# A change to a kernel

A Trainium2 kernel in raw Bass. Each change is traced through the code before it is run; then its result is given, and at the end why.

## The inputs

The reference program's inputs, by name, type and shape:

~~~text
x: float32 [4, 512, 256]
ctx_1024: float32 [4, 512, 256]
L0_ffn_rms_w: float32 [256]
L0_ffn_gate_w: float32 [8, 256]
L0_ffn_W1: float32 [8, 256, 1024]
L0_ffn_b1: float32 [8, 1024]
L0_ffn_W2: float32 [8, 1024, 256]
L0_ffn_b2: float32 [8, 256]
L1_xattn_Wq: float32 [256, 256]
L1_xattn_bq: float32 [256]
L1_xattn_Wk: float32 [256, 256]
L1_xattn_bk: float32 [256]
L1_xattn_Wv: float32 [256, 256]
L1_xattn_bv: float32 [256]
L1_xattn_Wo: float32 [256, 256]
L1_xattn_bo: float32 [256]
L1_ffn_gate_w: float32 [256, 8]
L1_ffn_w1: float32 [8, 256, 1024]
L1_ffn_w2: float32 [8, 1024, 256]
~~~

## The kernel

This version passes the check below. Parts that the changes do not touch are left out, as marked.

~~~python
from contextlib import ExitStack
import concourse.bass as bass
from concourse import mybir
ALU = mybir.AluOpType
ACT = mybir.ActivationFunctionType
AX = mybir.AxisListType
F32 = mybir.dt.float32
F32R = mybir.dt.float32r
BF16 = mybir.dt.bfloat16
I32 = mybir.dt.int32
U32 = mybir.dt.uint32
P = 128
B, T, D = 4, 512, 256
H, HD = 16, 16
E, F = 8, 1024
NT = B * T // P
TB = T // P
DC = D // P
FC = F // P
HG = 4
NG = H // HG
SLOTS = B * NG
STEPS = SLOTS * TB
VW = 32
PAIR = 2
HALF_P = P // 2
QK_ROWS = 3 * HD
BIAS_ROWS = 4
MAX_ROWS = 2 * PAIR
AHEAD = 8
SEL_TILES = B * T // P + E - 1
# ... lines 32 to 38 left out
        self.eng, self.sem, self.n = eng, sem, 0
# ... lines 40 to 55 left out
    for _ in range(3):
# ... lines 57 to 59 left out
class Memory:
# ... lines 61 to 67 stand in the diff
        for n in range(n_pieces.get(job[0], 1)):
            pieces.setdefault((t, pos), []).append((job, n))
            if n + 1 < n_pieces.get(job[0], 1):
                t, pos = (t, 1) if pos == 0 else (t + 1, 0)
        ended.setdefault((t, pos), []).append(job)
    for s in range(SLOTS):
        put(("m", s), 4 * s - 4)
    if layer == 0:
        first = [("q", 0), ("q", 1)]
        q_at = {i: (-6, -4)[i % 2] if i < 4 else 16 * (i // 2) - (26, 22)[i % 2] for i in range(2, 2 * B)}
# ... lines 78 to 91 stand in the diff
        for b in range(B):
# ... lines 93 to 99 left out
    steps = range(-AHEAD, STEPS + 12)
    index = {}
    for job in first + [job for t in steps for pos in range(2) for job, n in pieces.get((t, pos), []) if n == 0]:
        index[job] = len(index)
# ... lines 104 to 109 left out
        for half in range(2):
# ... lines 111 to 115 left out
def attention(nc, m, layer, dram):
    first, pieces, ended, steps, index, q_at = attention_schedule(layer)
# ... lines 118 to 120 left out
    M_ROWS = QK_ROWS + n_bias
    S_ROWS = M_ROWS + MAX_ROWS
    NV = 2 if layer == 0 else B
    with ExitStack() as ctx:
        def sb(name, shape, dt):
            return ctx.enter_context(nc.sbuf_tensor(f"a{layer}_{name}", shape, dt))
        def sem(name):
            return m.ctx.enter_context(nc.semaphore(f"a{layer}_{name}"))
        ka = sb("ka", [P, 2, NG, PAIR, T], F32R)
# ... lines 130 to 138 stand in the diff
        neg_max = sb("neg_max", [P, 2, TB, 2, 2, PAIR], F32R)
# ... lines 140 to 145 left out
        rstd = sb("rstd", [P, NT], F32)
# ... lines 147 to 152 stand in the diff
            sin_t = sb("sin_t", [P, T], F32)
            turn_a = sb("turn_a", [P, 2, DC, 2 * P], F32)
# ... lines 155 to 177 stand in the diff
        xn_ready = sem("xn_ready")
        misc_full = sem("misc_full")
        misc_free = sem("misc_free")
# ... lines 181 to 186 left out
        v_ready = sem("v_ready")
        pv_done = sem("pv_done")
# ... lines 189 to 191 left out
        pool_chain = sem("pool_chain")
# ... lines 193 to 200 stand in the diff
        channels = "(c p) t -> p c t"
# ... lines 202 to 207 stand in the diff
        def store_keys(eng, b):
            for r, part in enumerate((0, 0, 1)):
                eng.dma_start(k_scr[b, r].rearrange(channels, p=P), kst[:, part].bitcast(F32)).then_inc(k_stored if b else k_first, 16)
# ... lines 211 to 219 left out
        def split_keys(eng, chain, b):
            keys_free(eng, b)
            chain.link(eng.tensor_copy(kst[:, 0], kf[:]))
            eng.tensor_tensor(kst[:, 1], kf[:], kst[:, 0].bitcast(F32), ALU.subtract).then_inc(k_ready, 1)
        def rotated_keys(eng, chain, b):
            eng.wait_ge(ctx_in[b % 2], 16 * n_ctx * (b // 2 + 1))
            if b:
                eng.wait_ge(k_ready, b)
            eng.tensor_tensor(kf[:], ctx_t[:, b % 2], cos_t[:].unsqueeze(1).to_broadcast([P, DC, T]), ALU.mult)
            eng.tensor_tensor(kf2[:, 0], ctx_t[:, b % 2, 1], sin_t[:], ALU.mult)
            chain.link(eng.tensor_tensor(kf2[:, 1], ctx_t[:, b % 2, 0], sin_t[:], ALU.mult))
            eng.tensor_tensor(kf[:, 0], kf[:, 0], kf2[:, 0], ALU.subtract)
            chain.link(eng.tensor_tensor(kf[:, 1], kf[:, 1], kf2[:, 1], ALU.add))
            split_keys(eng, chain, b)
        def split_queries(eng, chain, i):
# ... lines 235 to 249 left out
            eng.tensor_tensor(qst[:, j, 1], q, qst[:, j, 0].bitcast(F32), ALU.subtract).then_inc(q_ready, 1)
        with nc.Block() as block:
# ... lines 252 to 288 stand in the diff
                    if b >= 2:
                        sp.wait_ge(st_full, 8 * (s - 2 * NG + 1))
                    for par in range(2):
                        rows = slice(par * HALF_P + M_ROWS, par * HALF_P + S_ROWS)
                        sp.dma_start(qa[rows, b % 2, g].bitcast(F32),
                                     max_t[MAX_ROWS * par:MAX_ROWS * (par + 1), s % 2].bitcast(F32).unsqueeze(1).to_broadcast([MAX_ROWS, PAIR, T])).then_inc(max_in[s % 2], 16)
                if layer == 0:
# ... lines 296 to 298 left out
                    sp.dma_start(cos_t[:], dram["cos_t"]).then_inc(consts_in, 16)
                    sp.dma_start(sin_t[:], dram["sin_t"]).then_inc(consts_in, 16)
                    sp.dma_start(ctx_v[:, 0], dram["ctx"][0].rearrange("p (j d) -> p j d", j=TB)).then_inc(ctx_in[0], 16)
                    for b in range(1, B):
# ... lines 303 to 329 stand in the diff
                        for part in range(2):
# ... lines 331 to 336 left out
            def _(pool):
# ... lines 338 to 352 left out
                def queries(i):
                    split_queries(pool, chain, i)
                    if i >= 2:
# ... lines 356 to 394 stand in the diff
                            if t == max(16 * b - 33, -AHEAD):
# ... lines 396 to 398 left out
                    for pos in range(2):
# ... lines 400 to 409 stand in the diff
                                pool.wait_ge(misc_free, index[job] + 1)
                                xs = x[:, TB * b:TB * (b + 1), g * HG * HD:(g + 1) * HG * HD]
                                pool.tensor_tensor(xs, xs, att[:, s % 2], ALU.add).then_inc(att_added, 1)
                    if layer == 1:
# ... lines 414 to 419 stand in the diff
            def _(pe):
                def job_m(job, n):
# ... lines 422 to 427 left out
                def job_o(job, n):
                    s = job[1]
                    pe.wait_ge(out_copied, s + 1)
                    for qt in range(TB):
                        ins = pe.transpose(misc[:, qt * P:(qt + 1) * P], out_sb[:, s % 2, qt * P:(qt + 1) * P], m.ident[:])
# ... lines 433 to 461 stand in the diff
                    for qt in range(TB):
                        ins = pe.transpose(misc[:, qt * P:(qt + 1) * P], att[:, qt, c * P:(c + 1) * P], m.ident[:])
                    return ins
                def job_a(job, jj):
                    _, b, half = job
                    qt = 2 * half + jj
                    pe.wait_ge(misc_free, index["at", b, 1] + 1)
# ... lines 469 to 479 stand in the diff
                        ins.then_inc(misc_full, 1)
                def take_unit(kind, n):
                    at = place[kind, n]
# ... lines 483 to 486 left out
                def maxima_scores(n):
# ... lines 488 to 490 left out
                    p, qt = w // TB, w % TB
# ... lines 492 to 498 stand in the diff
                        ins = pe.matmul(to[:, par], qa[rows, b % 2, g, p, qt * P:(qt + 1) * P], ka[rows, b % 2, g, p], start=True, stop=True)
# ... lines 500 to 513 left out
                def weigh(t, half):
# ... lines 515 to 518 left out
                    cols = slice(half * T // 2, (half + 1) * T // 2)
# ... lines 520 to 526 stand in the diff
                                pe.wait_ge(out_copied, s)
# ... lines 528 to 530 left out
                    if half == 1:
# ... lines 532 to 541 stand in the diff
                        scores(2 * t + half)
# ... lines 543 to 547 left out
            def _(act):
                def act_job(job):
                    if job[0] in ("o", "a"):
                        return
                    act.wait_ge(misc_full, index[job] + 1)
                    if job[0] == "m":
                        s = job[1]
                        if s >= 2:
# ... lines 556 to 588 stand in the diff
                        k = 2 * i + j
                        to, of = xn[:, i % 2, j], x[:, k]
                        if layer == 0:
# ... lines 592 to 605 stand in the diff
                            normed(i)
# ... lines 607 to 622 left out
            def _(dve):
                chain = Counter(dve, dve_chain)
                def added(b):
                    dve.wait_ge(x_in[b], 16)
                    y = probs[:].rearrange("p a h t -> p (a h t)")
                    for i in range(TB * b, TB * (b + 1)):
                        ins = dve.scalar_tensor_tensor(x[:, i], y[:, D * i:D * (i + 1)], m.score[:, i:i + 1], x[:, i], ALU.mult, ALU.add)
                    chain.link(ins)
                def tile_stats(b0, b1):
                    tiles = range(TB * b0, TB * b1)
                    cols = slice(TB * b0, TB * b1)
                    for i in tiles:
                        if layer == 0:
                            dve.wait_ge(x_in[i // TB], 16)
                        ins = dve.bn_stats(stats[:, i], x[:, i])
                    chain.link(ins)
                    for i in tiles:
                        ins = dve.bn_aggr(mv[:, i], stats[:, i])
                    chain.link(ins)
                    rsqrt(dve, chain, rstd[:, cols], mv[:, cols, 1], [z[:, cols] for z in tmp], 1.0, LN_EPS)
                    dve.scalar_tensor_tensor(neg_mean[:, cols], mv[:, cols, 0], -1.0, rstd[:, cols], ALU.mult, ALU.mult).then_inc(stats_done, 1)
# ... lines 644 to 683 left out
                if layer == 0:
                    dve.wait_ge(consts_in, 16 * n_const)
# ... lines 686 to 700 stand in the diff
        def sem(name):
            return m.ctx.enter_context(nc.semaphore(f"e0_{name}"))
        x = m.x
        xn = sb("xn", [P, NT, D], F32)
        xnt = sb("xnt", [P, 4, DC, 2, P], F32)
# ... lines 706 to 709 left out
        steps = sb("steps", [P, NT], F32)
        before = sb("before", [P, E, E], F32)
# ... lines 712 to 744 left out
        high = sb("high", [P, SEL_TILES], F32)
# ... lines 746 to 750 left out
        xs = sb("xs", [P, 2, D], F32)
# ... lines 752 to 757 stand in the diff
        xl_ready = sem("xl_ready")
        xt_full = sem("xt_full")
        xt_copied = sem("xt_copied")
# ... lines 761 to 777 left out
# ... lines 778 to 783 stand in the diff
        with nc.Block() as block:
            @block.sync
            def _(sp):
                for dst, src in consts:
                    sp.dma_start(dst[:], dram[src]).then_inc(consts_in, 16)
# ... lines 789 to 794 stand in the diff
# ... lines 795 to 799 left out
                        sp.dma_start(wts[:, k, w1_cols:], dram["w0"][bass.ds(e, 1), :, w1_cols:].rearrange("a p f -> (a p) f")).then_inc(w2_in[k], 16)
                turns(sp, n_tiles // 2, turn_of_loop)
                turn_of_loop(n_tiles // 2, range(1))
                for k in range(2):
                    sp.wait_ge(y_stored[k], 16 * ((n_tiles + 1 - k) // 2))
            @block.gpsimd
            def _(pool):
# ... lines 807 to 816 left out
                for n in range(n_tiles):
                    gather(n + 2)
                    pool.wait_ge(y_copied, n + 1)
# ... lines 820 to 830 stand in the diff
# ... lines 831 to 841 left out
            def _(pe):
# ... lines 843 to 849 stand in the diff
                        if r >= 4:
                            pe.wait_ge(xt_copied, r - 3)
# ... lines 852 to 859 left out
                    pe.wait_ge(xt_copied, r - 1)
                    for j in range(2):
                        i = 2 * (r - 2) + j
# ... lines 863 to 870 stand in the diff
                              onehot_b[:, i:i + 1].to_broadcast([P, NT - 1 - i, E]), start=(i == 0), stop=False, skip_group_check=True)
                pe.matmul(m.ps_misc[:, 0:NT * E], upper_b[:], flat, start=False, stop=True, skip_group_check=True)
# ... lines 873 to 879 stand in the diff
                ins.then_inc(table_full, 1)
                def turn(k):
# ... lines 882 to 888 stand in the diff
                def turn_of_loop(it, ks=range(2)):
                    for k in ks:
# ... lines 891 to 906 left out
                        for fc in range(FC):
                            if fc % 4 == 0:
                                pe.wait_ge(hid_ready, 8 * n + 4 + fc)
                            ins = pe.matmul(m.ps_max[:, k, 0:D], hid[:, k, fc], wts[:, k, w1_cols + fc * D:w1_cols + (fc + 1) * D], start=(fc == 0), stop=(fc == FC - 1))
# ... lines 911 to 916 stand in the diff
# ... lines 917 to 997 left out
def moe_top_k(nc, m, dram):
    with ExitStack() as ctx:
        def sb(name, shape, dt):
            return ctx.enter_context(nc.sbuf_tensor(f"e1_{name}", shape, dt))
        def sem(name):
            return m.ctx.enter_context(nc.semaphore(f"e1_{name}"))
# ... lines 1004 to 1009 left out
        xn = sb("xn", [P, NT, D], F32)
        xnt = sb("xnt", [P, 4, 2, DC, P], F32)
# ... lines 1012 to 1023 left out
        rows = sb("rows", [PICKS, 2, T // 2], F32)
# ... lines 1025 to 1028 left out
        first = sb("first", [P, NE], F32)
# ... lines 1030 to 1040 left out
        consts_in = sem("consts_in")
# ... lines 1042 to 1046 left out
        xt_copied = sem("xt_copied")
# ... lines 1048 to 1077 left out
        with nc.Block() as block:
# ... lines 1079 to 1162 left out
                def keep_awake(n):
                    for _ in range(n):
                        pe.matmul(m.ps_st[:, 3, 0:P], m.ident[:], m.ident[:], start=True, stop=True)
# ... lines 1166 to 1235 left out
            def _(dve):
# ... lines 1237 to 1312 left out
                for b in range(B):
# ... lines 1314 to 1317 left out
                    dve.tensor_tensor(x[:, TB * b:TB * (b + 1)], x[:, TB * b:TB * (b + 1)], half_b[:, b % 2], ALU.add).then_inc(out_ready, 1)
# ... lines 1319 to 1324 stand in the diff
    m.ps_ring = ctx.enter_context(nc.psum_tensor("ps_ring", [P, 6, 512], F32))
    m.ps_max = m.ps_ring[:, 0:2]
    m.ps_st = m.ps_ring[:, 2:6]
    m.ps_out = ctx.enter_context(nc.psum_tensor("ps_out", [P, 512], F32))
    m.ps_misc = ctx.enter_context(nc.psum_tensor("ps_misc", [P, 512], F32))
    m.ident_in = ctx.enter_context(nc.semaphore("ident_in"))
    for name, shape in (("q_scr", (B, 3, D, T)), ("k_scr", (B, 3, D, T)),
                        ("ys", (B * T + SEL_TILES * P, D)), ("xl", (B * T, D)), ("acc", (B * T, D))):
        dram[name] = nc.dram_tensor(f"scratch_{name}", shape, F32).ap()
# ... lines 1334 to 1337 left out
        _, stages = setup(nc, ctx, dram)
# ... lines 1339 to 1351 left out
    bias = (scaled[:, None] * np.arange(T, dtype=f)[None]).reshape(NG, PAIR, 2, T).transpose(2, 0, 1, 3).astype(f)
# ... lines 1353 to 1374 left out
def laid_out(np, i):
    chunks = lambda w: np.ascontiguousarray(w.reshape(DC, P, -1).transpose(1, 0, 2))
    ctx = np.asarray(i["ctx_1024"])
    turned = np.arange(D).reshape(H // 2, 2, HD).transpose(2, 1, 0).reshape(D)
    ctx_t = ctx.transpose(0, 2, 1)[:, turned].reshape(B, DC, P, T).transpose(0, 2, 1, 3).reshape(B, P, DC * T)
    tiled = lambda a: np.ascontiguousarray(a.reshape(B, TB, P, D).transpose(0, 2, 1, 3).reshape(B, P, TB * D))
    rep = lambda v: np.ascontiguousarray(np.broadcast_to(v, (P, v.shape[-1])))
# ... lines 1382 to 1387 left out
    return {
# ... lines 1389 to 1392 left out
# ... lines 1393 to 1399 stand in the diff
def kernel(**inputs):
# ... lines 1401 to 1405 left out
    arrays, dram = {}, {}
    for name, a in {**laid_out(np, inputs), **shape_constants(np)}.items():
        arrays[f"in_{name}"] = a
        dram[name] = nc.dram_tensor(f"in_{name}", a.shape, _mybir.dt.from_np(a.dtype), kind="ExternalInput").ap()
    dram["out"] = nc.dram_tensor("out_x", (B, T, D), F32, kind="ExternalOutput").ap()
    program(nc, dram)
    return run(nc, [arrays], core_ids=[0]).results[0]["out_x"]
~~~

## The check

Each version is built for the chip and then run in the instruction-level simulator with its race detector on. The run must end, and the outputs must be finite and agree with the reference within bounds. A version can fail by a data race, a semaphore race, a deadlock, NaN or inf, wrong values, a read of memory that it has not written, or a refusal by the build. The simulator fills memory that was never written with NaN and refuses most reads of bytes that still belong to an earlier tile.

## Change 1, to the kernel above

~~~diff
--- before.py
+++ after.py
@@ -61,7 +61,7 @@
     pass
 def attention_schedule(layer):
     pieces, ended = {}, {}
-    n_pieces = {"k": 2, "v": 2, "a": 2}
+    n_pieces = {"a": 2}
     if layer == 1:
         n_pieces["q"] = 2
     def put(job, t, pos=1):
@@ -78,14 +78,11 @@
         for i, t in q_at.items():
             put(("q", i), t)
     else:
-        first = [("k", 0, 0), ("k", 0, 1), ("v", 0, 0), ("v", 0, 1), ("k", 1, 0), ("k", 1, 1)]
-        first += [("qt", 0), ("qt", 1), ("q", 0), ("q", 1), ("v", 1, 0), ("v", 1, 1), ("k", 2, 0), ("k", 2, 1)]
+        first = [("qt", 0), ("qt", 1), ("q", 0), ("q", 1)]
         q_at = {i: (-7, -5)[i % 2] if i < 4 else 16 * (i // 2) - (30, 26)[i % 2] for i in range(2, 2 * B)}
         for i, t in q_at.items():
             put(("qt", i), t)
             put(("q", i), t + 1, 0)
-        for n, job in enumerate((("v", 2, 0), ("v", 2, 1), ("k", 3, 0), ("k", 3, 1), ("v", 3, 0), ("v", 3, 1))):
-            put(job, (-2, 1, 5, 9, 10, 13)[n], 0)
     for s in range(SLOTS):
         put(("o", s), 4 * s + 7)
     if layer == 1:
@@ -130,9 +127,6 @@
         qa = sb("qa", [P, 2, NG, PAIR, T], F32R)
         probs = sb("probs", [P, 3, HG, T], F32)
         vaug = sb("vaug", [P, NV, TB, H, VW], F32)
-        ctx_t = sb("ctx_t", [P, 2, DC, T], F32)
-        kf = sb("kf", [P, DC, T], F32)
-        kst = sb("kst", [P, 2, DC, T], F32R)
         qx = sb("qx", [P, 2, DC, 2 * P], F32)
         qst = sb("qst", [P, 2, 2, DC, 2 * P], F32R)
         xn = sb("xn", [P, 2, 2, D], F32)
@@ -147,6 +141,9 @@
         neg_mean = sb("neg_mean", [P, NT], F32)
         tmp = [sb(f"tmp{i}", [P, NT], F32) for i in range(2)]
         if layer == 0:
+            ctx_t = sb("ctx_t", [P, 2, DC, T], F32)
+            kf = sb("kf", [P, DC, T], F32)
+            kst = sb("kst", [P, 2, DC, T], F32R)
             ctx_v = sb("ctx_v", [P, 2, TB, D], F32)
             kf2 = sb("kf2", [P, DC, T], F32)
             cos_t = sb("cos_t", [P, T], F32)
@@ -155,23 +152,28 @@
             turn_b = sb("turn_b", [P, 2, DC, 2 * P], F32)
             att = sb("att", [P, 2, TB, HG * HD], F32)
         else:
-            wq, wk, wv, wo = (sb(f"w{c}", [P, DC, D], F32) for c in "qkvo")
-            bqk = sb("bqk", [P, 2, DC], F32)
-            bv = sb("bv", [P, D], F32)
-            bo = sb("bo", [P, D], F32)
+            wq, wv, wo, bqk, ctx_t = m.wq, m.wv, m.wo, m.bqk, m.ctx_t
+            bo = sb("bo_all", [P, D], F32)
+            exp_first = sb("exp_first", [P, 1], F32)
             xnt = sb("xnt", [P, 2, DC, 2 * P], F32)
             att = sb("att", [P, TB, D], F32)
             att_t = sb("att_t", [P, DC, T], F32)
         x_in = [sem(f"x_in{b}") for b in range(B)]
-        consts_in = sem("consts_in")
+        if layer == 0:
+            consts_in = sem("consts_in")
+            ctx_in = [sem(f"ctx_in{i}") for i in range(2)]
+            k_ready = sem("k_ready")
+            k_first = sem("k_first")
+            k_stored = sem("k_stored")
+        else:
+            k_loaded = [[sem(f"k_loaded{i}{part}") for part in range(2)] for i in range(2)]
+            v_full = sem("v_full")
+            bo_full = sem("bo_full")
+            bo_ready = sem("bo_ready")
         rows_in = sem("rows_in")
-        ctx_in = [sem(f"ctx_in{i}") for i in range(2)]
         vaug_set = sem("vaug_set")
-        k_ready = sem("k_ready")
         q_ready = sem("q_ready")
-        k_first = sem("k_first")
         q_first = sem("q_first")
-        k_stored = sem("k_stored")
         q_stored = [sem(f"q_stored{i}") for i in range(2)]
         loaded = [sem(f"loaded{i}") for i in range(2)]
         stats_done = sem("stats_done")
@@ -193,8 +195,8 @@
         x = m.x
         misc = m.ps_misc
         ring = m.ps_ring
-        n_const = 2 if layer == 0 else 7
-        n_ctx = 2 if layer == 0 else 1
+        n_const = 2
+        n_ctx = 2
         n_rows = 6 if layer == 0 else 2
         k_scr = dram["k_scr"]
         q_scr = dram["q_scr"]
@@ -202,6 +204,8 @@
         def unit(kind, n):
             r = 2 * (place[kind, n] % 3)
             return ring[:, r:r + 2]
+        def bank(job):
+            return ring[:, index[job]] if layer == 1 and job in first else misc
         def groups(b, part):
             cut = 1 if b == 0 else 2
             return (0, cut) if part == 0 else (cut, NG)
@@ -252,37 +256,44 @@
             @block.sync
             def _(sp):
                 def load_ctx(b):
-                    if layer == 0 and b >= 2:
+                    if b >= 2:
                         sp.wait_ge(k_ready, b - 1)
                         sp.wait_ge(v_ready, b - 1)
-                    if layer == 1 and b >= 2:
-                        sp.wait_ge(misc_free, index["v", b - 2, 1] + 1)
                     sp.dma_start(ctx_t[:, b % 2], dram["ctx_t"][b].rearrange("p (c t) -> p c t", c=DC)).then_inc(ctx_in[b % 2], 16)
-                    if layer == 0:
-                        sp.dma_start(ctx_v[:, b % 2], dram["ctx"][b].rearrange("p (j d) -> p j d", j=TB)).then_inc(ctx_in[b % 2], 16)
+                    sp.dma_start(ctx_v[:, b % 2], dram["ctx"][b].rearrange("p (j d) -> p j d", j=TB)).then_inc(ctx_in[b % 2], 16)
                 def load_x(b):
                     sp.dma_start(x[:, TB * b:TB * (b + 1)], dram["x"][b].rearrange("p (j d) -> p j d", j=TB)).then_inc(x_in[b], 16)
                 def load_y(b):
                     y = probs[:].rearrange("p a h t -> p (a h t)")[:, TB * D * b:TB * D * (b + 1)].rearrange("p (j d) -> p j d", j=TB)
                     sp.dma_start(y, dram["ys"][T * b:T * (b + 1)].rearrange("(j p) d -> p j d", p=P)).then_inc(x_in[b], 16)
+                def rows_in_place(dst, scr, b, part, par):
+                    g0, g1 = groups(b, part)
+                    rows = slice(par * HALF_P, par * HALF_P + QK_ROWS)
+                    cols = slice((par * HG * PAIR + PAIR * g0) * T, (par * HG * PAIR + PAIR * g1) * T)
+                    return sp.dma_start(dst[rows, b % 2, g0:g1].rearrange("r g p t -> r (g p t)").bitcast(F32),
+                                        scr[b].rearrange("r (d h) t -> (r d) (h t)", d=HD)[:, cols])
+                def load_keys(b, part):
+                    for par in range(2):
+                        rows_in_place(ka, k_scr, b, part, par).then_inc(k_loaded[b % 2][part], 16)
                 def load(b, part):
                     if part == 0:
                         if b == 0:
-                            sp.wait_ge(k_first, 48)
+                            if layer == 0:
+                                sp.wait_ge(k_first, 48)
                             sp.wait_ge(q_first, 96)
                         else:
-                            sp.wait_ge(k_stored, 48 * b)
+                            if layer == 0:
+                                sp.wait_ge(k_stored, 48 * b)
                             for j in range(2):
                                 sp.wait_ge(q_stored[j], 48 * b)
                         if b >= 2:
                             sp.wait_ge(st_full, 8 * NG * (b - 1))
-                    g0, g1 = groups(b, part)
+                    if layer == 1 and b >= 2:
+                        load_keys(b, part)
                     for par in range(2):
-                        rows = slice(par * HALF_P, par * HALF_P + QK_ROWS)
-                        cols = slice((par * HG * PAIR + PAIR * g0) * T, (par * HG * PAIR + PAIR * g1) * T)
-                        for dst, scr in ((qa, q_scr), (ka, k_scr)):
-                            sp.dma_start(dst[rows, b % 2, g0:g1].rearrange("r g p t -> r (g p t)").bitcast(F32),
-                                         scr[b].rearrange("r (d h) t -> (r d) (h t)", d=HD)[:, cols]).then_inc(loaded[part], 16)
+                        rows_in_place(qa, q_scr, b, part, par).then_inc(loaded[part], 16)
+                        if layer == 0:
+                            rows_in_place(ka, k_scr, b, part, par).then_inc(loaded[part], 16)
                 def load_max(s):
                     b, g = s // NG, s % NG
                     sp.wait_ge(misc_free, index["m", s] + 1)
@@ -303,27 +314,25 @@
                         load_x(b)
                     load_ctx(1)
                 else:
+                    sp.wait_ge(m.k_stored, 48 * B)
                     load_y(0)
-                    load_ctx(0)
-                    for dst, src in ((wk, "wk"), (bqk, "bqk"), (wv, "wv"), (bv, "bv"), (wq, "wq")):
-                        sp.dma_start(dst[:], dram[src]).then_inc(consts_in, 16)
-                    load_ctx(1)
-                    for b in range(1, B):
-                        load_y(b)
-                    for dst, src in ((wo, "wo"), (bo, "bo")):
-                        sp.dma_start(dst[:], dram[src]).then_inc(consts_in, 16)
-                sp.wait_ge(k_ready, 1)
-                store_keys(sp, 0)
+                    load_y(1)
+                    load_keys(0, 0)
+                    load_y(2)
+                    load_y(3)
+                    load_keys(0, 1)
+                if layer == 0:
+                    sp.wait_ge(k_ready, 1)
+                    store_keys(sp, 0)
                 sp.wait_ge(q_ready, 2)
                 for i in range(2):
                     store_queries(sp, i)
-                if layer == 1:
-                    load_ctx(2)
                 for part in range(2):
                     load(0, part)
+                if layer == 1:
+                    for part in range(2):
+                        load_keys(1, part)
                 for t in steps:
-                    if layer == 1 and t == steps[0]:
-                        load_ctx(3)
                     for b in range(1, B):
                         if layer == 0 and b >= 2 and t == 16 * b - 38:
                             load_ctx(b)
@@ -356,39 +365,20 @@
                         pool.wait_ge(q_ready, i + 1)
                         store_queries(pool, i)
                 def keys(b):
-                    if layer == 0:
-                        rotated_keys(pool, chain, b)
-                    else:
-                        pool.wait_ge(misc_free, index["k", b, 1] + 1)
-                        split_keys(pool, chain, b)
+                    rotated_keys(pool, chain, b)
                     if b:
                         pool.wait_ge(k_ready, b + 1)
                         store_keys(pool, b)
                 def values(b):
-                    if layer == 0:
-                        if b >= 2:
-                            pool.wait_ge(pv_done, 16 * (b - 1))
-                        pool.wait_ge(vaug_set, 1)
-                        pool.wait_ge(ctx_in[b % 2], 16 * n_ctx * (b // 2 + 1))
-                        pool.tensor_copy(vaug[:, b % 2, :, :, 0:HD], ctx_v[:, b % 2].rearrange("p j (h d) -> p j h d", d=HD)).then_inc(v_ready, 1)
-                        return
-                    pool.wait_ge(misc_free, index["v", b, 1] + 1)
-                    for j in range(TB):
-                        v = vaug[:, b, j, :, 0:HD]
-                        ins = pool.tensor_tensor(v, v, bv[:].rearrange("p (h d) -> p h d", d=HD), ALU.add)
-                    ins.then_inc(v_ready, 1)
-                pool.wait_ge(consts_in, 16 * n_const)
+                    if b >= 2:
+                        pool.wait_ge(pv_done, 16 * (b - 1))
+                    pool.wait_ge(vaug_set, 1)
+                    pool.wait_ge(ctx_in[b % 2], 16 * n_ctx * (b // 2 + 1))
+                    pool.tensor_copy(vaug[:, b % 2, :, :, 0:HD], ctx_v[:, b % 2].rearrange("p j (h d) -> p j h d", d=HD)).then_inc(v_ready, 1)
                 if layer == 0:
+                    pool.wait_ge(consts_in, 16 * n_const)
                     queries(0)
                     values(0)
-                else:
-                    keys(0)
-                    values(0)
-                    keys(1)
-                    queries(0)
-                    queries(1)
-                    values(1)
-                    keys(2)
                 for t in steps:
                     if layer == 0:
                         for b in range(1, B):
@@ -400,10 +390,6 @@
                         for job in ended.get((t, pos), []):
                             if job[0] == "q":
                                 queries(job[1])
-                            if job[0] == "k" and job[2] == 1:
-                                keys(job[1])
-                            if job[0] == "v" and job[2] == 1:
-                                values(job[1])
                             if job[0] == "o" and layer == 0:
                                 s = job[1]
                                 b, g = s // NG, s % NG
@@ -414,6 +400,7 @@
                         for b in range(B):
                             if t == max(16 * b - 12, -2):
                                 pool.wait_ge(xn_ready, 4 * (b + 1))
+                                pool.wait_ge(bo_ready, 1)
                                 xs = x[:, TB * b:TB * (b + 1)]
                                 pool.tensor_tensor(xs, xs, bo[:].unsqueeze(1).to_broadcast([P, TB, D]), ALU.add).then_inc(att_added, 1)
             @block.tensor
@@ -433,29 +420,35 @@
                     return ins
                 def job_xt(job, n):
                     i = job[1]
+                    to = bank(job)
                     pe.wait_ge(xn_ready, 2 * (i + 1))
                     for c in range(DC):
                         for j in range(2):
-                            ins = pe.transpose(misc[:, (2 * c + j) * P:(2 * c + j + 1) * P], xn[:, i % 2, j, c * P:(c + 1) * P], m.ident[:])
+                            ins = pe.transpose(to[:, (2 * c + j) * P:(2 * c + j + 1) * P], xn[:, i % 2, j, c * P:(c + 1) * P], m.ident[:])
                     return ins
                 def job_q1(job, o):
                     i = job[1]
                     if o == 0:
                         pe.wait_ge(misc_free, index["qt", i] + 1)
                     for c in range(DC):
-                        ins = pe.matmul(misc[:, 2 * o * P:2 * (o + 1) * P], wq[:, c, o * P:(o + 1) * P], xnt[:, i % 2, c], start=(c == 0), stop=(c == DC - 1))
+                        ins = pe.matmul(bank(job)[:, 2 * o * P:2 * (o + 1) * P], wq[:, c, o * P:(o + 1) * P], xnt[:, i % 2, c], start=(c == 0), stop=(c == DC - 1))
                     return ins
-                def job_k(job, c):
-                    _, b, o = job
-                    pe.wait_ge(ctx_in[b % 2], 16 * (b // 2 + 1))
-                    return pe.matmul(misc[:], wk[:, c, o * P:(o + 1) * P], ctx_t[:, b % 2, c], start=(c == 0), stop=(c == DC - 1))
-                def job_v(job, jj):
-                    _, b, half = job
-                    pe.wait_ge(ctx_in[b % 2], 16 * (b // 2 + 1))
-                    j = 2 * half + jj
+                def values(n):
+                    b, half = n // 2, n % 2
+                    if n >= 2:
+                        pe.wait_ge(v_ready, n - 1)
+                    for jj in range(2):
+                        j = 2 * half + jj
+                        for c in range(DC):
+                            ins = pe.matmul(ring[:, 4 + n % 2, jj * D:(jj + 1) * D], ctx_t[:, b, c, j * P:(j + 1) * P], wv[:, c], start=(c == 0), stop=(c == DC - 1))
+                    ins.then_inc(v_full, 1)
+                def bias_out():
                     for c in range(DC):
-                        ins = pe.matmul(misc[:, jj * D:(jj + 1) * D], ctx_t[:, b % 2, c, j * P:(j + 1) * P], wv[:, c], start=(c == 0), stop=(c == DC - 1))
-                    return ins
+                        ins = pe.matmul(m.ps_out[:, 0:D], m.bv_t[:, c:c + 1].to_broadcast([P, P]), wo[:, c], start=(c == 0), stop=(c == DC - 1))
+                    ins.then_inc(bo_full, 1)
+                def keep_awake(n):
+                    for _ in range(n):
+                        pe.matmul(m.ps_out[:, D:D + P], m.ident[:], m.ident[:], start=True, stop=True)
                 def job_at(job, n):
                     _, b, c = job
                     pe.wait_ge(misc_free, index["o", NG * b + NG - 1] + 1)
@@ -469,11 +462,11 @@
                     for c in range(DC):
                         ins = pe.matmul(misc[:, jj * D:(jj + 1) * D], att_t[:, c, qt * P:(qt + 1) * P], wo[:, c], start=(c == 0), stop=(c == DC - 1))
                     return ins
-                run = {"m": job_m, "o": job_o, "k": job_k, "v": job_v, "at": job_at, "a": job_a,
+                run = {"m": job_m, "o": job_o, "at": job_at, "a": job_a,
                        "q": job_xt if layer == 0 else job_q1, "qt": job_xt}
-                last_piece = {"k": 1, "v": 1, "a": 1, "q": layer}
+                last_piece = {"a": 1, "q": layer}
                 def piece(job, n):
-                    if n == 0 and index[job]:
+                    if n == 0 and index[job] and not (layer == 1 and job in first):
                         pe.wait_ge(misc_free, index[job])
                     ins = run[job[0]](job, n)
                     if n == last_piece.get(job[0], 0):
@@ -492,7 +485,11 @@
                     b, g = s // NG, s % NG
                     for part in range(2):
                         if w == 0 and g == groups(b, part)[0]:
-                            pe.wait_ge(loaded[part], 64 * (b + 1))
+                            if layer == 0:
+                                pe.wait_ge(loaded[part], 64 * (b + 1))
+                            else:
+                                pe.wait_ge(loaded[part], 32 * (b + 1))
+                                pe.wait_ge(k_loaded[b % 2][part], 32 * (b // 2 + 1))
                     to = take_unit("m", n)
                     for par in range(2):
                         rows = slice(par * HALF_P, par * HALF_P + M_ROWS)
@@ -520,7 +517,7 @@
                     if half == 0:
                         pe.wait_ge(exp_done, 2 * t + 2)
                         if kc == 0:
-                            pe.wait_ge(v_ready, b + 1)
+                            pe.wait_ge(v_ready, b + 1 if layer == 0 else 2 * (b + 1))
                             if layer == 1:
                                 pe.wait_ge(vaug_set, 1)
                             if s:
@@ -532,10 +529,20 @@
                         ins.then_inc(pv_done, 1)
                 pe.wait_ge(m.ident_in, 16)
                 if layer == 1:
-                    pe.wait_ge(consts_in, 16 * n_const)
+                    pe.wait_ge(m.a1_consts_in, 80)
+                    for n in range(4):
+                        values(n)
                 for job in first:
                     for n in range(last_piece.get(job[0], 0) + 1):
                         piece(job, n)
+                if layer == 1:
+                    for n in range(4, 2 * B):
+                        values(n)
+                    bias_out()
+                    keep_awake(24)
+                    pe.wait_ge(misc_free, len(first))
+                    pe.wait_ge(v_ready, 2 * B)
+                    pe.wait_ge(bo_ready, 1)
                 pe.wait_ge(rows_in, 16 * n_rows)
                 for t in steps:
                     for half in range(2):
@@ -556,33 +563,26 @@
                             act.wait_ge(max_in[s % 2], 32 * (s // 2))
                         nc.scalar.copy(max_t[:, s % 2], misc[0:2 * MAX_ROWS]).then_inc(misc_free, 1)
                     elif job[0] == "qt":
-                        nc.scalar.copy(xnt[:, job[1] % 2], misc[:].rearrange("p (c t) -> p c t", c=DC)).then_inc(misc_free, 1)
+                        nc.scalar.copy(xnt[:, job[1] % 2], bank(job)[:].rearrange("p (c t) -> p c t", c=DC)).then_inc(misc_free, 1)
                     elif job[0] == "q":
                         i = job[1]
                         if i >= 2:
                             act.wait_ge(q_ready, max(i - 1, 2))
-                        src = misc[:].rearrange("p (c t) -> p c t", c=DC)
+                        src = bank(job)[:].rearrange("p (c t) -> p c t", c=DC)
                         if layer == 0:
                             nc.scalar.copy(qx[:, i % 2], src).then_inc(misc_free, 1)
                         else:
+                            to = qst[:, i, 0] if i < 2 else qx[:, i % 2]
                             for o in range(DC):
-                                ins = nc.scalar.activation(qx[:, i % 2, o], src[:, o], ACT.Identity, bias=bqk[:, 0, o:o + 1])
+                                ins = nc.scalar.activation(to[:, o], src[:, o], ACT.Identity, bias=bqk[:, 0, o:o + 1])
                             ins.then_inc(misc_free, 1)
-                    elif job[0] == "k":
-                        _, b, o = job
-                        if b:
-                            act.wait_ge(k_ready, b)
-                        nc.scalar.activation(kf[:, o], misc[:], ACT.Identity, bias=bqk[:, 1, o:o + 1]).then_inc(misc_free, 1)
-                    elif job[0] == "v":
-                        _, b, half = job
-                        nc.scalar.copy(vaug[:, b, 2 * half:2 * half + 2, :, 0:HD], misc[:].rearrange("p (j h d) -> p j h d", j=2, d=HD)).then_inc(misc_free, 1)
                     elif job[0] == "at":
                         _, b, c = job
                         if b:
                             act.wait_ge(misc_full, index["a", b - 1, 1] + 1)
                         nc.scalar.copy(att_t[:, c], misc[:]).then_inc(misc_free, 1)
                 def normed(i):
-                    act.wait_ge(stats_done, 1 if i < 2 else 2)
+                    act.wait_ge(stats_done, (1 if i < 2 else 2) if layer == 0 else min(i // 2 + 1, 3))
                     if i >= 2:
                         act.wait_ge(misc_full, index[norm_kind, i - 2] + 1)
                     for j in range(2):
@@ -592,14 +592,24 @@
                             to = to.rearrange("p (d e h) -> p h e d", e=2, d=HD)
                             of = of.rearrange("p (h e d) -> p h e d", e=2, d=HD)
                         nc.scalar.activation(to, of, ACT.Identity, bias=neg_mean[:, k:k + 1], scale=rstd[:, k:k + 1]).then_inc(xn_ready, 1)
+                def values(n):
+                    b, half = n // 2, n % 2
+                    act.wait_ge(v_full, n + 1)
+                    nc.scalar.copy(vaug[:, b, 2 * half:2 * half + 2, :, 0:HD], ring[:, 4 + n % 2].rearrange("p (j h d) -> p j h d", j=2, d=HD)).then_inc(v_ready, 1)
                 if layer == 1:
-                    act.wait_ge(consts_in, 16 * n_const)
+                    nc.scalar.activation(exp_first[:], m.ident[:, 0:1], ACT.Exp)
+                    act.wait_ge(m.a1_consts_in, 80)
                     act.wait_ge(vaug_set, 1)
+                    for n in range(4):
+                        values(n)
                 for job in first:
                     if job == (norm_kind, 0):
                         normed(0)
                         normed(1)
                     act_job(job)
+                if layer == 1:
+                    for n in range(4, 2 * B):
+                        values(n)
                 for t in steps:
                     for i in range(2, 2 * B):
                         if t == max(q_at[i] - 3, steps[0]):
@@ -686,15 +696,33 @@
                     rotated_keys(dve, chain, 0)
                     split_queries(dve, chain, 1)
                 else:
-                    for b in range(1, B):
+                    added(1)
+                    tile_stats(1, 2)
+                    for i in range(2):
+                        dve.wait_ge(misc_free, index["q", i] + 1)
+                        for o in range(DC):
+                            ins = dve.scalar_tensor_tensor(qst[:, i, 1, o], bank(("q", i))[:, 2 * o * P:2 * (o + 1) * P], bqk[:, 0, o:o + 1], qst[:, i, 0, o].bitcast(F32), ALU.add, ALU.subtract)
+                        ins.then_inc(q_ready, 1)
+                    for b in range(2, B):
                         added(b)
-                tile_stats(1, B)
+                    dve.wait_ge(bo_full, 1)
+                    dve.tensor_tensor(bo[:], m.ps_out[:, 0:D], m.bo[:], ALU.add).then_inc(bo_ready, 1)
+                tile_stats(1 if layer == 0 else 2, B)
                 for t in steps:
                     for half in range(2):
                         maxima(2 * (t + AHEAD) + half)
                         for job in ended.get((t, half), []):
                             dve_job(job)
+    if layer == 1:
+        m.between.close()
 def moe_top1(nc, m, dram):
+    def kept(name, shape, dt):
+        return m.between.enter_context(nc.sbuf_tensor(f"a1_{name}", shape, dt))
+    m.ctx_t = kept("ctx_t", [P, B, DC, T], F32)
+    m.wq, m.wv, m.wo = (kept(f"w{c}", [P, DC, D], F32) for c in "qvo")
+    m.bqk = kept("bqk", [P, 2, DC], F32)
+    m.bv_t = kept("bv_t", [P, DC], F32)
+    m.bo = kept("bo", [P, D], F32)
     with ExitStack() as ctx:
         def sb(name, shape, dt):
             return ctx.enter_context(nc.sbuf_tensor(f"e0_{name}", shape, dt))
@@ -752,6 +780,10 @@
         xst = sb("xst", [P, 2, DC, P], F32)
         hid = sb("hid", [P, 2, FC, P], F32)
         ys = sb("ys", [P, 2, D], F32)
+        wk = sb("wk", [P, DC, D], F32)
+        minus = sb("minus", [P, P], F32R)
+        kst = sb("kst", [P, B, 2, DC, T], F32R)
+        silu_first = sb("silu_first", [P, 1], F32)
         consts_in = sem("consts_in")
         xl_stored = sem("xl_stored")
         stats_done = sem("stats_done")
@@ -778,6 +810,21 @@
         y_copied = sem("y_copied")
         y_stored = [sem(f"y_stored{i}") for i in range(2)]
         dve_chain = sem("dve_chain")
+        wk_in = sem("wk_in")
+        ctx_in = [sem(f"ctx_in{b}") for b in range(B)]
+        m.a1_consts_in = sem("a1_consts_in")
+        m.k_stored = sem("k_stored")
+        k_full = sem("k_full")
+        k_high = sem("k_high")
+        k_rest = sem("k_rest")
+        k_low = sem("k_low")
+        N_KEYS = B * DC
+        def key_bank(u):
+            return m.ps_max[:, u] if u < 2 else m.ps_st[:, (u - 2) % 3]
+        def store_keys(eng, b):
+            eng.wait_ge(k_low, DC * (b + 1))
+            for r, part in enumerate((0, 0, 1)):
+                eng.dma_start(dram["k_scr"][b, r].rearrange("(c p) t -> p c t", p=P), kst[:, b, part].bitcast(F32)).then_inc(m.k_stored, 16)
         consts = ((rms_t, "rms_t"), (gate, "gate0"), (upper, "upper"), (tie, "tie"), (steps, "steps"), (before, "before"), (tile_no, "tile_no"), (lane_no, "lane_no"), (place, "place"))
         w1_cols = DC * F
         n_tiles = SEL_TILES
@@ -789,6 +836,8 @@
                 for b in range(B):
                     sp.wait_ge(xl_ready, TB * (b + 1))
                     sp.dma_start(dram["xl"][T * b:T * (b + 1)].rearrange("(j p) d -> p j d", p=P), xn[:, TB * b:TB * (b + 1)]).then_inc(xl_stored, 16)
+                for b in range(2):
+                    store_keys(sp, b)
                 sp.wait_ge(routed, 1)
                 def turn_of_loop(i, ks=range(2)):
                     for k in ks:
@@ -820,11 +869,47 @@
                     pool.indirect_dma_start(dram["ys"], bass.IndirectOffsetOnAxis(to_row[:, n:n + 1], 0), ys[:, n % 2], None).then_inc(y_stored[n % 2], 16)
             @block.scalar
             def _(act):
+                def load_ctx(b):
+                    act.dma_start(m.ctx_t[:, b], dram["ctx_t"][b].rearrange("p (c t) -> p c t", c=DC)).then_inc(ctx_in[b], 16)
+                def high(u):
+                    act.wait_ge(k_full, u + 1)
+                    nc.scalar.activation(kst[:, u // DC, 0, u % DC], key_bank(u), ACT.Identity, bias=m.bqk[:, 1, u % DC:u % DC + 1]).then_inc(k_high, 1)
+                def low(u):
+                    act.wait_ge(k_rest, u + 1)
+                    nc.scalar.activation(kst[:, u // DC, 1, u % DC], key_bank(u), ACT.Identity, bias=m.bqk[:, 1, u % DC:u % DC + 1]).then_inc(k_low, 1)
+                load_ctx(0)
+                act.dma_start(wk[:], dram["wk"]).then_inc(wk_in, 16)
+                act.dma_start(m.bqk[:], dram["bqk"]).then_inc(wk_in, 16)
+                nc.scalar.activation(minus[:], m.ident[:], ACT.Identity, scale=-1.0)
+                for b in range(1, B):
+                    load_ctx(b)
+                for dst, src in ((m.wv, "wv"), (m.wq, "wq"), (m.bv_t, "bv_t"), (m.wo, "wo"), (m.bo, "bo")):
+                    act.dma_start(dst[:], dram[src]).then_inc(m.a1_consts_in, 16)
                 for i in range(NT):
-                    act.wait_ge(stats_done, 1)
+                    if i == 0:
+                        act.wait_ge(stats_done, 1)
                     nc.scalar.activation(xn[:, i], x[:, i], ACT.Identity, bias=neg_mean[:, i:i + 1], scale=rstd[:, i:i + 1]).then_inc(xl_ready, 1)
+                    if i == 3:
+                        act.wait_ge(wk_in, 32)
+                        high(0)
+                    if i == 5:
+                        high(1)
+                low(0)
+                low(1)
+                high(2)
                 act.wait_ge(max_off, 1)
                 nc.scalar.activation(prob[:], work[:], ACT.Exp).then_inc(exp_done, 1)
+                high(3)
+                low(2)
+                low(3)
+                high(4)
+                for u in range(5, N_KEYS):
+                    high(u)
+                    low(u - 1)
+                low(N_KEYS - 1)
+                for b in range(2, B):
+                    store_keys(act, b)
+                nc.scalar.activation(silu_first[:], m.ident[:, 0:1], ACT.Silu)
                 def turn_of_loop(it, ks=range(2)):
                     for k in ks:
                         n = it * 2 + k
@@ -843,7 +928,22 @@
                 def keep_awake(n):
                     for _ in range(n):
                         pe.matmul(m.ps_st[:, 3, 0:P], m.ident[:], m.ident[:], start=True, stop=True)
-                keep_awake(48)
+                def keys(u):
+                    b, o = u // DC, u % DC
+                    if o == 0:
+                        pe.wait_ge(ctx_in[b], 16)
+                    if u >= 5:
+                        pe.wait_ge(k_low, u - 2)
+                    for c in range(DC):
+                        ins = pe.matmul(key_bank(u), wk[:, c, o * P:(o + 1) * P], m.ctx_t[:, b, c], start=(c == 0), stop=False, skip_group_check=True)
+                    ins.then_inc(k_full, 1)
+                def keys_rest(u):
+                    pe.wait_ge(k_high, u + 1)
+                    pe.matmul(key_bank(u), minus[:], kst[:, u // DC, 0, u % DC], start=False, stop=True, skip_group_check=True).then_inc(k_rest, 1)
+                keep_awake(20)
+                pe.wait_ge(wk_in, 32)
+                keys(0)
+                keys(1)
                 for r in range(NT // 2 + 2):
                     if r < NT // 2:
                         pe.wait_ge(xl_ready, 2 * r + 2)
@@ -863,8 +963,14 @@
                         for c in range(DC):
                             ins = pe.matmul(m.ps_out[:, i * E:(i + 1) * E], xnt[:, (r - 2) % 4, c, j], gate[:, c], start=(c == 0), stop=(c == DC - 1))
                     ins.then_inc(logits_full, 1)
-                keep_awake(20)
+                keys_rest(0)
+                keys_rest(1)
+                pe.wait_ge(xt_copied, NT // 2)
+                keys(2)
+                keys(3)
+                keys_rest(2)
                 pe.wait_ge(onehot_ready, 1)
+                pe.wait_ge(k_low, 2)
                 flat = onehot_b[:].rearrange("p n e -> p (n e)")
                 for i in range(NT - 1):
                     pe.matmul(m.ps_misc[:, (i + 1) * E:NT * E].rearrange("p (n e) -> p n e", e=E), ones_b[:],
@@ -873,7 +979,11 @@
                 for i in range(NT):
                     ins = pe.matmul(m.ps_max[:, 0, 0:E], ones_b[:], onehot_b[:, i], start=(i == 0), stop=(i == NT - 1))
                 ins.then_inc(ranks_full, 1)
-                keep_awake(30)
+                keys_rest(3)
+                keys(4)
+                for u in range(5, N_KEYS):
+                    keys(u)
+                    keys_rest(u - 1)
                 pe.wait_ge(places_ready, 1)
                 for i in range(NT):
                     ins = pe.matmul(m.ps_max[:, 1, 0:2 * SEL_TILES], in_lane[:, i], numbers_b[:, i].rearrange("p a n -> p (a n)"), start=(i == 0), stop=(i == NT - 1))
@@ -882,7 +992,9 @@
                     for c in range(DC):
                         ins = pe.transpose(m.ps_misc[:, c * P:(c + 1) * P], xs[:, k, c * P:(c + 1) * P], m.ident[:])
                     return ins
+                keys_rest(N_KEYS - 1)
                 keep_awake(28)
+                pe.wait_ge(k_low, N_KEYS)
                 pe.wait_ge(xs_in[0], 16)
                 ins = turn(0)
                 ins.then_inc(xst_full, 1)
@@ -911,6 +1023,7 @@
                         ins.then_inc(y_full, 1)
                 turns(pe, n_tiles // 2, turn_of_loop)
                 turn_of_loop(n_tiles // 2, range(1))
+                keep_awake(16)
             @block.vector
             def _(dve):
                 chain = Counter(dve, dve_chain)
@@ -1319,6 +1432,7 @@
 def setup(nc, ctx, dram):
     m = Memory()
     m.ctx = ctx
+    m.between = ctx.enter_context(ExitStack())
     m.x = ctx.enter_context(nc.sbuf_tensor("x_res", [P, NT, D], F32))
     m.ident = ctx.enter_context(nc.sbuf_tensor("ident", [P, P], F32))
     m.score = ctx.enter_context(nc.sbuf_tensor("score", [P, NT], F32))
@@ -1393,7 +1507,7 @@
         "wq": chunks(np.asarray(i["L1_xattn_Wq"]).T[:, turned]), "wk": chunks(np.asarray(i["L1_xattn_Wk"]).T[turned][:, turned]),
         "wv": chunks(np.asarray(i["L1_xattn_Wv"]).T[turned]), "wo": chunks(np.asarray(i["L1_xattn_Wo"]).T),
         "bqk": np.ascontiguousarray(np.stack([np.asarray(i["L1_xattn_bq"])[turned].reshape(DC, P).T, np.asarray(i["L1_xattn_bk"])[turned].reshape(DC, P).T], axis=1)),
-        "bv": rep(np.asarray(i["L1_xattn_bv"])), "bo": rep(np.asarray(i["L1_xattn_bo"])),
+        "bv_t": np.ascontiguousarray(np.asarray(i["L1_xattn_bv"]).reshape(DC, P).T), "bo": rep(np.asarray(i["L1_xattn_bo"])),
         "gate1": chunks(np.asarray(i["L1_ffn_gate_w"])),
         "w1": np.ascontiguousarray(np.concatenate(experts(np.asarray(i["L1_ffn_w1"]), np.asarray(i["L1_ffn_w2"])), axis=2)),
     }
~~~

### Trace

1. Hunks in order.
   - `attention_schedule`: layer 1 loses its "k" and "v" jobs, and `first` becomes qt0, qt1, q0, q1.
   - Layer 1 buffers: ctx_t, kf and kst become layer 0 only, and weights come from `m`. New are bo_all, exp_first, and semaphores k_loaded, v_full, bo_full, bo_ready.
   - `bank(job)`: ring banks 0 to 3 serve the first jobs.
   - Sync: key loads are split from query loads, with a wait on `m.k_stored`.
   - Pool: no keys or values in layer 1, and a wait on bo_ready.
   - PE: values in ring banks 4 and 5, bias_out and keep_awake in ps_out, new counts.
   - ACT: direct qst write, values, a new stats_done count.
   - DVE: low part of q0 and q1, and the bo sum.
   - `moe_top1`: kept tensors, wk, minus, kst, eight key units, and stores to k_scr.
   - `setup` gains `between`; `bv_t` replaces `bv`.

2. Space. Layer 1 drops ctx_t 8192, kf 4096, kst 8192, weights 8192, bqk 16, bv and bo 2048: 30736 B. It gains the kept 16384+6144+16+8+1024 and bo_all 1024: 24600 B, plus 4 B. It shrinks. `moe_top1` gains about 59 KB beside printed buffers of roughly 95 KB (x_res and two weight slots included), with some sizes left out. No overflow is visible. `between` closes after the layer 1 stack, so stack order holds.

3. Key units in PSUM. `key_bank` gives u=0,1 the ps_max banks and u=2,3,4 ps_st 0,1,2; u=5 returns to ps_st 0. `keys(5)` waits `k_low` 3, which means low(2) has finished. `keys(7)` waits 5, after low(4), which used ps_st 2. Reuse closes on `pe.wait_ge(k_low, u - 2)`. Counts into `m.ps_max[:, 0, 0:E]` come after `pe.wait_ge(k_low, 2)`. Where the xnt transposes land is left out.

4. Can the key chain deadlock? ACT at i=3 needs k_full 1, and PE issued `keys(0)` before its loop. low(0) needs k_rest 1, which PE gives after the loop, when all 16 xl_ready increments exist. high(2) needs `keys(2)`, sent after xt_copied 8. `keys_rest(2)` needs k_high 3, given before ACT waits for max_off. low(3) needs `keys_rest(3)`, after the rank matmuls, which depend on no later ACT key step. At u=5: keys(5), high(5), keys_rest(4), low(4). At the end `keys_rest(7)` precedes low(7). The printed order has no cycle.

5. Key arithmetic. PSUM holds K without bias; high is round(K+b). `minus` times high leaves K-high, and low adds b. The second matmul uses start=False on bits set by its own group, and no other start touches that bank between. Both operands are F32R. The split is right. `minus` is written on ACT before high(0), so k_high covers it.

6. Are all key stores counted? Sync stores b=0,1 and ACT stores b=2,3, three DMAs of 16 each: 12*16=192, equal to `sp.wait_ge(m.k_stored, 48 * B)`. k_scr is therefore complete before layer 1 reads it.

7. Who protects the SBUF source of those stores? `kst` belongs to the e0 stack, freed when `moe_top1` ends. At the block end sync waits only `y_stored`; no printed line waits for k_stored there. In layer 1 only sync waits on it. The vaug initialisation behind vaug_set, and the first four ACT values writes, do not depend on that sync wait: PE reaches the first four values through `m.a1_consts_in`, a different set of DMAs. The printed sizes put kst (32 KB) past about 73 KB of e0 data. Layer 1 has ka and qa (64 KB), probs to 88 KB and vaug to 120 KB from the same base. Overlap with vaug is likely, though exact offsets are left out. ACT issued the last stores before the expert loop, so in time they end early; in ordering terms the reads appear unordered with the new writes. This is an open suspicion.

8. Query start. qt0, qt1, q0, q1 take ring 0,1,2,3. ACT writes `qst[:, i, 0]`; DVE waits `misc_free, index["q", i] + 1` (3 and 4) and reads ring 2 or 3. PE enters maxima units only after misc_free 4, v_ready 8 and bo_ready 1. DVE executes in order, so bo_ready also covers its reads of ring 2 and 3. The scalar_tensor_tensor has one PSUM tensor input, which is legal.

9. Values. n=0,1 take ring 4,5; n=2 waits v_ready 1; n=7 waits 6. ACT runs 0 to 3, then first, then 4 to 7, matching PE. Weigh for b=3 waits 8. These counts close.

10. Loads. Each batch adds 32 to loaded[part]; PE waits 32(b+1). k_loaded[0] gets 32 at b=0 and 64 at b=2, which matches `32 * (b // 2 + 1)`. stats_done gets 1, 2, 3 for batches 0, 1 and 2-3; `min(i // 2 + 1, 3)` agrees.

11. Bias. `bias_out` sums bv_t over c against wo into `m.ps_out[:, 0:D]`. Softmax weights sum to one, so folding bv through Wo is right. m.bo and wo are covered by 80 = 5*16, and pool waits bo_ready.

12. What follows bias_out on PE? `ins.then_inc(bo_full, 1)`, then `keep_awake(24)` writing `m.ps_out[:, D:D + P]` with no wait. DVE does `dve.wait_ge(bo_full, 1)` and reads `m.ps_out[:, 0:D]`. ps_out is [P, 512] F32, 2048 B, exactly one bank. Columns 0:256 and 256:384 are disjoint bytes but share the bank and all four quadrants. The Trainium skill's PSUM page says a TensorE write and a VectorE read in one bank and quadrant at once raise PSUM_COLLISION, even at disjoint columns.

13. Does any line separate them? PE's wait on bo_ready comes after keep_awake. DVE's earlier work after q1 is eight scalar_tensor_tensor operations of 256 columns. PE meanwhile has four value groups of four fp32 matmuls plus bias_out, so DVE is probably parked on bo_full and starts exactly as the 24 matmuls run. The overlap is both unordered and likely in time. The `keep_awake` in `moe_top1` uses ps_st bank 3, which key_bank excludes; here no such separation exists.

14. The new `keep_awake(16)` after the experts also uses ps_st 3. PE has by then waited hid_ready 8n+8, so hidden reads are over.

15. Weighing. Step 12 is the firmest fault: PE writes and DVE reads one bank with no semaphore between them. Step 7 adds a possible SBUF race against outstanding store reads, met slightly earlier if the detector orders by completion. Both are data races. Deadlock, space and values trace clean. The remaining doubt is whether same-bank, disjoint-column access is reported. The forecast is a data race.

Verdict before the run: it fails with a data race (chance of passing: 30 in 100).

### Result

The version failed with a data race.

~~~text
RaceCondition: Single-core race (core 0)
WRITE(a1_vaug) without proper synchronization with prior op READ(e0_kst) that updates e0_k_stored to 128, but this WRITE only waited on e0_k_stored >= 96. The prior op is SDMA packets on HWDGE queue of Activation (qActDynamicHW) engines 0,1,2,3,4,5,6,7,8,9,10,11,12,13,14,15 (#12 on engine 0).
Prior Instruction I-3532 : ACT DMACopy out=[dt.float32@scratch_k_scr_set+917504:[[512, 128], [65536, 2], [1, 512]]] in=[dt.float32@e0_kst_set+4096:[[8192, 128], [512, 2], [1, 512]]] queue=qActDynamicHW mode=Copy oob_is_err=True cce_op=AluOpType.bypass single_packet=False ant_dge_precooked=True  update:S[e0_k_stored]+=16
Current Instruction I-4426 :  PL Memset out=[dt.float32@a1_vaug_set+16:[[8192, 128], [32, 256]]] mode=Const constant=1065353216 
~~~

## Trying a fix

Step 7 found this: `I-3532` stores `kst` batch 2, row 1 (786432 + 131072 = 917504), yet Pool's `a1_vaug` memset has waited `e0_k_stored` only to 96, not 128. `moe_top1` must count all 192 before `kst` is freed, which covers every later reuse.

~~~diff
--- before.py
+++ after.py
@@ -852,4 +852,5 @@
                 for k in range(2):
                     sp.wait_ge(y_stored[k], 16 * ((n_tiles + 1 - k) // 2))
+                sp.wait_ge(m.k_stored, 48 * B)
             @block.gpsimd
             def _(pool):
~~~

Twelve stores add exactly 192, so sync's wait at the end of the block covers every read of `kst` before the next block starts. That rests on the block's end joining the engines, as the `y_stored` waits there suggest. No key store depends on sync after that point, so no cycle appears. The remaining risk is step 12: `keep_awake(24)` and the DVE read share the `ps_out` bank, which the first race may have hidden. Chance of passing: 77 in 100.

The patched version failed with a data race.

~~~text
PsumBankConflict: PSUM bank conflict (core 0): DVE READ(ps_out) and the earlier PE WRITE(ps_out) both use PSUM bank 6, partitions 0-31, and nothing orders them: the earlier instruction is PE instruction #2042 and engine DVE is only synchronized with PE instructions through #2032. Two engines may not access one 2048-byte PSUM bank within the same 32-partition quadrant at the same time, reads included and whether or not their bytes overlap (here partitions 0-127 on PE and 0-127 on DVE): the bank is one single-ported RAM per partition and the hardware does not arbitrate. On trn2 the NEFF runs to completion and NRT reports TRAINIUM_NC_ERROR_TYPE_PSUM_COLLISION (NRT_EXEC_COMPLETED_WITH_ERR, code 1004), a colliding read can return corrupted data and a colliding Activation or DVE write is mostly dropped; measured for every pairing of a PE write, an Activation read or write and a DVE read or write in one block, clean across quadrants and across banks. Order the two with a semaphore wait, or put them on different banks. (neuron-cc's scheduler fences such pairs, in a pass concourse does not ru
~~~

### A second try, on top of the first

The `kst` race is gone, and the fault of step 12, which it hid, now shows. DVE reads `ps_out`, bank 6, synchronized with PE only through #2032, while PE's #2042 writes the same bank. That fits ten instructions past `bias_out`, inside `keep_awake(24)`. The message is cut at its end. `bo_full` is raised on the last matmul of `bias_out`. After it, `m.ps_out[:, D:D + P]` is written 24 times before `pe.wait_ge(bo_ready, 1)`, while DVE reads `m.ps_out[:, 0:D]` after `bo_full`. The columns differ but the bank and quadrants do not. The dummy matmuls need a bank that no engine reads then. In layer 1 the `first` jobs use ring banks 0 to 3 and the values banks 4 and 5, so `misc` stands idle. Waiting for `bo_ready` first would also be ordered, but the matmuls would no longer fill that wait.

~~~diff
--- before.py
+++ after.py
@@ -449,5 +449,5 @@
                 def keep_awake(n):
                     for _ in range(n):
-                        pe.matmul(m.ps_out[:, D:D + P], m.ident[:], m.ident[:], start=True, stop=True)
+                        pe.matmul(misc[:, 0:P], m.ident[:], m.ident[:], start=True, stop=True)
                 def job_at(job, n):
                     _, b, c = job
~~~

PE then leaves `ps_out` alone between `bias_out` and the wait for `bo_ready`, so the DVE read stands alone there. The first use of `misc` by a job comes later on PE, in queue order, and its readers wait for `misc_full`. No count or size changes. A later fault in layer 1 or in the left-out lines could still have been hidden, which keeps some doubt. Chance of passing: 84 in 100.

The patched version passed the check.

The runs confirm both faults: the `kst` race goes with the first patch, the `ps_out` conflict with the second, though the patched version was not run on a chip. The patch cures both. All that is given up is freedom for key stores to finish past the block's end. Sync's wait for `m.k_stored` in layer 1 is now redundant and could go. The new `misc` target was only tested together with the first patch.

## Why change 1 failed

The rule for the first fault is in the Trainium skill's DMA page: only the full completion increment shows that a DMA's data has moved. Until the full count is awaited, or something else orders later work behind its reads, its SBUF source may still be in use. Before the change the keys were stored inside layer 1's own block, and no key store read a buffer of `moe_top1`.

The second fault rests on the skill's PSUM page: two engines may not access one bank in one quadrant at once, and distinct columns do not help. Before the change the bias sum in `ps_out` and its dummy matmuls did not exist.

On a chip the expert loop probably gives the store reads time, but nothing guarantees it. A late read would store `vaug`'s ones as keys (not run).

The trace in hindsight. The trace found both faults and ranked them against the order in which they were reported. Step 7 holds the first one, down to "Overlap with vaug is likely", while step 15 calls step 12 "the firmest fault". The second run bears step 12 out and settles step 15's doubt: an access to the same bank at disjoint columns is reported.

The first result settles step 7's overlap and the missing order. Steps 3, 8, 9 and 10 hold on their counts. Step 2's "roughly 95 KB" cannot be recounted, because the lines that declare some of those buffers, the weight slots among them, are left out. Step 5's "no other start touches that bank between" rests on left-out transpose targets. Step 13's "starts exactly as the 24 matmuls run" and step 7's "end early" are timing guesses.

To carry over. When a change adds sync or ACT DMAs that read a scoped SBUF buffer, check that every later write to those bytes that nothing else orders behind those reads is ordered after a wait for their full semaphore count; a wait before the scope's block ends does this. A wait on one engine in the next block does not by itself hold back another engine that rewrites those bytes. Give dummy matmuls a PSUM bank that no other engine accesses meanwhile, or order them against its accesses with a wait; other columns of the same bank and quadrant are not enough.
